# A change to a kernel

A Trainium2 kernel in Tile. Each change is traced through the code before it is run; then its result is given, and at the end why.

## The inputs

From the reference program:

~~~python
kernel_name = 'mk_sandwich_d1_jaxref_r4_e9ebc0'
_drawn_inputs = setup_inputs
def setup_inputs(seed: int=0):
    np.random.seed(seed)
    _w = jnp.asarray
    def _L0_attn_setup():
        import jax, jax.numpy as jnp
        import numpy as np
        B, S, HIDDEN = (2, 512, 1024)
        TP = 2
        PART = HIDDEN // TP
        NUM_HEADS = 16 // TP
        HEAD_DIM = PART // NUM_HEADS
        MASKED_BIAS = -10000.0
        key = jax.random.key(seed)
        k_x, k_wq, k_bq, k_wo, k_bo = jax.random.split(key, 5)
        x = jax.random.normal(k_x, (B, S, HIDDEN), dtype=jnp.float32)
        w_qkv = jax.random.normal(k_wq, (3 * PART, HIDDEN), dtype=jnp.float32) * 0.02
        b_qkv = jax.random.normal(k_bq, (3 * PART,), dtype=jnp.float32) * 0.02
        w_o = jax.random.normal(k_wo, (HIDDEN, PART), dtype=jnp.float32) * 0.02
        b_o = jax.random.normal(k_bo, (HIDDEN,), dtype=jnp.float32) * 0.02
        return {'x': x, 'w_qkv': w_qkv, 'b_qkv': b_qkv, 'w_o': w_o, 'b_o': b_o}
    _L0_attn_in = _L0_attn_setup()
    def _L0_ffn_setup():
        import jax, jax.numpy as jnp
        import numpy as np
        RANKS = (8, 16, 32, 64)
        TOPK = 1
        SCALING = 1.0 / 4
        key = jax.random.key(seed)
        ks = jax.random.split(key, 7)
        D_IN, D_OUT, MAX_R, N_RANKS = (1024, 1024, 64, len(RANKS))
        B_, S_ = (4, 512)
        return {'hidden_states': jax.random.normal(ks[0], (B_, S_, D_IN), jnp.float32), 'W': jax.random.normal(ks[1], (D_OUT, D_IN), jnp.float32) * 0.02, 'b': jax.random.normal(ks[2], (D_OUT,), jnp.float32) * 0.02, 'A': jax.random.normal(ks[3], (MAX_R, D_IN), jnp.float32) * 0.02, 'B': jnp.zeros((D_OUT, MAX_R), jnp.float32) + jax.random.normal(ks[4], (D_OUT, MAX_R), jnp.float32) * 0.02, 'gate_w': jax.random.normal(ks[5], (N_RANKS, D_IN), jnp.float32) * 0.02, 'gate_b': jax.random.normal(ks[6], (N_RANKS,), jnp.float32) * 0.02}
    _L0_ffn_in = _L0_ffn_setup()
    _d = {'L0_attn_x': _L0_attn_in['x'], 'L0_attn_w_qkv': _L0_attn_in['w_qkv'], 'L0_attn_b_qkv': _L0_attn_in['b_qkv'], 'L0_attn_w_o': _L0_attn_in['w_o'], 'L0_attn_b_o': _L0_attn_in['b_o'], 'L0_ffn_W': _L0_ffn_in['W'], 'L0_ffn_b': _L0_ffn_in['b'], 'L0_ffn_A': _L0_ffn_in['A'], 'L0_ffn_B': _L0_ffn_in['B'], 'L0_ffn_gate_w': _L0_ffn_in['gate_w'], 'L0_ffn_gate_b': _L0_ffn_in['gate_b']}
    _x0 = _d['L0_attn_x']
    _d['L0_attn_x'] = jax.random.normal(jax.random.fold_in(jax.random.key(seed), 1), (8, 512, 1024), dtype=_x0.dtype)
    del _x0
    return _d
def setup_inputs(seed=0):
    import zlib
    import numpy as np
    out = dict(_drawn_inputs(seed))
    spreads = {}
    factors = {'L0_ffn_b': 3.238, 'L0_ffn_gate_b': 22.242}
    for name, (base, spread) in spreads.items():
        noise = np.random.default_rng([zlib.crc32(name.encode()), seed]).standard_normal(out[name].shape)
        drawn = base * np.exp(spread * noise) if base else spread * noise
        out[name] = jnp.asarray(drawn.astype(out[name].dtype))
    for name, factor in factors.items():
        out[name] = (out[name] * factor).astype(out[name].dtype)
    return out
~~~

## The kernel

This version passes the check below.

~~~python
from contextlib import ExitStack
import concourse.bass as bass
import concourse.tile as tile
from concourse import mybir, bass_isa
from concourse._compat import with_exitstack
F32 = mybir.dt.float32
F16 = mybir.dt.float16
I32 = mybir.dt.int32
AF = mybir.ActivationFunctionType
ALU = mybir.AluOpType
AX = mybir.AxisListType
PSUM = bass.MemoryType.PSUM
DRAM = bass.MemoryType.DRAM
EPS = 1e-5
BIG = 1e30
TINY = 2.0 ** -20
@with_exitstack
def kernel_body(
    ctx: ExitStack,
    tc: tile.TileContext,
    x: bass.AP,
    wqkv: bass.AP,
    bqkv: bass.AP,
    wo: bass.AP,
    bo: bass.AP,
    wf: bass.AP,
    bf: bass.AP,
    ag: bass.AP,
    bl: bass.AP,
    gb: bass.AP,
    jinv: bass.AP,
    rinv: bass.AP,
    out: bass.AP,
):
    nc = tc.nc
    P = 128
    NB, S, D = x.shape
    NT = S // P
    KC = D // P
    NP = 4
    R = 64
    G = 4
    cp = ctx.enter_context(tc.tile_pool(name="const", bufs=1))
    wp = ctx.enter_context(tc.tile_pool(name="wts", bufs=1))
    fp = ctx.enter_context(tc.tile_pool(name="f4", bufs=1))
    hp = ctx.enter_context(tc.tile_pool(name="half", bufs=1))
    sp = ctx.enter_context(tc.tile_pool(name="small", bufs=4))
    dp = ctx.enter_context(tc.tile_pool(name="dram", bufs=1, space=DRAM))
    pmm = ctx.enter_context(tc.tile_pool(name="pmm", bufs=3, space=PSUM))
    ps2 = ctx.enter_context(tc.tile_pool(name="ps2", bufs=2, space=PSUM))
    pav = ctx.enter_context(tc.tile_pool(name="pav", bufs=1, space=PSUM))
    uid = [0]
    def T(pool, shape, dt, tag, bufs=None):
        uid[0] += 1
        kw = {} if bufs is None else {"bufs": bufs}
        return pool.tile(shape, dt, tag=tag, name=f"{tag}_{uid[0]}", **kw)
    cols = cp.tile([P, 192], F32, tag="cols", name="cols")
    ncol = [0]
    def C(shape, dt, name):
        if len(shape) == 2 and shape[1] <= 12:
            ncol[0] += shape[1]
            assert ncol[0] <= 192
            return cols[:, ncol[0] - shape[1] : ncol[0]]
        return cp.tile(shape, dt, tag=name, name=name)
    def small(w, tag):
        return T(sp, [P, w], F32, tag)
    S_STEP, AV_LAG = 20, 64
    V, A, G_, PE, SY = nc.vector, nc.scalar, nc.gpsimd, nc.tensor, nc.sync
    mask = C([P, S], F32, "mask")
    G_.memset(mask, 0.0)
    G_.affine_select(
        out=mask[:, S - P :], in_=mask[:, S - P :], pattern=[[-1, P]],
        compare_op=ALU.is_ge, fill=-BIG, base=0, channel_multiplier=1,
    )
    bq_raw = C([P, 12], F32, "bq_raw")
    SY.dma_start(out=bq_raw, in_=bqkv)
    bq_abs = C([P, 12], F32, "bq_abs")
    V.tensor_scalar(bq_abs, bq_raw, -1.0, None, ALU.mult)
    V.tensor_tensor(bq_abs, bq_abs, bq_raw, ALU.max)
    V.tensor_scalar(bq_abs, bq_abs, 2.0 ** -10, None, ALU.mult)
    mhalf = C([P, 1], F32, "mhalf")
    G_.memset(mhalf, -0.5)
    def pow2(m, pref):
        n = m.shape[1]
        r = C([P, n], F32, pref + "_r")
        G_.partition_all_reduce(r, m, P, bass_isa.ReduceOp.max)
        V.tensor_scalar(r, r, TINY, None, ALU.max)
        p = C([P, n], F32, pref + "_p")
        V.tensor_scalar(p.bitcast(I32), r.bitcast(I32), 0x7F800000, None, ALU.bitwise_and)
        i = C([P, n], F32, pref + "_i")
        V.tensor_scalar(i.bitcast(I32), p.bitcast(I32), -1, 254 << 23, ALU.mult, ALU.add)
        return p, i
    def absmax(dst, src):
        V.tensor_reduce(dst, src, AX.X, ALU.max, apply_absolute_value=True)
    def split(dst_hi, dst_lo, src, scale):
        A.activation(dst_hi, src, AF.Copy, scale=scale)
        V.scalar_tensor_tensor(dst_lo, src, scale, dst_hi, ALU.mult, ALU.subtract)
    w = {}
    def new_weights():
        w["A"] = T(wp, [P, 2, KC, S], F16, "wA")
        w["B"] = T(wp, [P, 2, 4, KC, P], F16, "wB")
        w["C"] = T(wp, [P, 2, 4, KC, P], F16, "wC")
    new_weights()
    w["O"] = T(wp, [P, 2, NP, D], F16, "wO")
    bq = C([P, 8], F32, "bq")
    esc = C([P, NP], F32, "esc")
    nesc = C([P, NP], F32, "nesc")
    bv = C([P, NP], F32, "bv")
    qk_p, qk_s, vs = {}, {}, {}
    def load_x(b, t):
        xt = T(fp, [P, D], F32, "f4", 4)
        SY.dma_start(out=xt, in_=x[b, t * P : (t + 1) * P, :])
        return xt
    def load_chunk(c):
        st = T(fp, [P, KC, P], F32, "f4", 4)
        SY.dma_start(out=st, in_=wqkv[c])
        return st
    def chunk_max(dst, st, c):
        absmax(dst, st.rearrange("p a b -> p (a b)"))
        V.tensor_tensor(dst, dst, bq_abs[:, c : c + 1], ALU.max)
    def split_qk(c, st):
        pair, isk = c % 4, c // 4
        wt = w["B"] if pair < 2 else w["C"]
        n = (pair % 2) * 2 + isk
        split(wt[:, 0, n], wt[:, 1, n], st, qk_s[c])
    def split_v(j, st):
        split(
            w["A"][:, 0, :, j * P : (j + 1) * P], w["A"][:, 1, :, j * P : (j + 1) * P], st, vs["s"]
        )
    def prep_qk(c):
        pair, isk = c % 4, c // 4
        st = load_chunk(c)
        m = C([P, 1], F32, f"m_{c}")
        chunk_max(m, st, c)
        p, i = pow2(m, f"w{c}")
        qk_s[c] = C([P, 1], F32, f"sw_{c}")
        V.tensor_scalar(qk_s[c], i, 4.0, None, ALU.mult)
        V.tensor_scalar(bq[:, c : c + 1], bq_raw[:, c : c + 1], i, 8.0, ALU.mult, ALU.mult)
        split_qk(c, st)
        qk_p[c] = p
        if isk:
            V.tensor_scalar(esc[:, pair : pair + 1], p, qk_p[pair], 1.0 / 64, ALU.mult, ALU.mult)
            V.tensor_scalar(nesc[:, pair : pair + 1], esc[:, pair : pair + 1], -1.0, None, ALU.mult)
    def prep_v():
        m4 = C([P, 4], F32, "m_v4")
        sts = []
        for j in range(4):
            st = load_chunk(8 + j)
            chunk_max(m4[:, j : j + 1], st, 8 + j)
            sts.append(st)
        m = C([P, 1], F32, "m_v")
        V.tensor_reduce(m, m4, AX.X, ALU.max)
        p, i = pow2(m, "wv")
        vs["i"] = i
        vs["s"] = C([P, 1], F32, "sw_v")
        V.tensor_scalar(vs["s"], i, 4.0, None, ALU.mult)
        V.tensor_scalar(bv, bq_raw[:, 8:12], i, 8.0, ALU.mult, ALU.mult)
        for j in range(4):
            split_v(j, sts[j])
    def reload_weights():
        new_weights()
        for c in range(8):
            split_qk(c, load_chunk(c))
        for j in range(4):
            split_v(j, load_chunk(8 + j))
    bo_s = C([P, D], F32, "bo_s")
    eps_a = C([P, 1], F32, "eps_a")
    def prep_o():
        m4 = C([P, 4], F32, "m_o4")
        for j in range(4):
            st = T(fp, [P, D], F32, "f4", 4)
            SY.dma_start(out=st, in_=wo[j])
            absmax(m4[:, j : j + 1], st)
        m = C([P, 1], F32, "m_o")
        V.tensor_reduce(m, m4, AX.X, ALU.max)
        p, i = pow2(m, "wo")
        sc = C([P, 1], F32, "sw_o")
        V.tensor_scalar(sc, i, 2.0 ** 13, None, ALU.mult)
        for j in range(4):
            st = T(fp, [P, D], F32, "f4", 4)
            SY.dma_start(out=st, in_=wo[j])
            split(w["O"][:, 0, j, :], w["O"][:, 1, j, :], st, sc)
        sa = C([P, 1], F32, "sa")
        V.tensor_scalar(sa, sc, vs["i"], 8.0, ALU.mult, ALU.mult)
        SY.dma_start(out=bo_s, in_=bo.partition_broadcast(P))
        V.tensor_scalar(bo_s, bo_s, sa, None, ALU.mult)
        V.tensor_scalar(eps_a, sa, sa, EPS, ALU.mult, ALU.mult)
    def ln_stats(halves, eps, mul):
        st6 = T(sp, [P, 2, 6], F32, "st6")
        for k, h in enumerate(halves):
            V.bn_stats(st6[:, k, :], h)
        mv = small(2, "mv")
        V.bn_aggr(mv, st6)
        v = small(1, "lnv")
        if isinstance(eps, float):
            G_.tensor_scalar(v, mv[:, 1:2], eps, None, ALU.add)
        else:
            G_.tensor_tensor(v, mv[:, 1:2], eps, ALU.add)
        y = small(1, "lny")
        G_.tensor_tensor(y, v, mhalf, ALU.pow)
        t = small(1, "lnt")
        G_.tensor_tensor(t, y, y, ALU.mult)
        G_.tensor_tensor(t, t, v, ALU.mult)
        G_.tensor_scalar(t, t, -0.5 * mul, 1.5 * mul, ALU.mult, ALU.add)
        rstd = small(1, "rstd")
        G_.tensor_tensor(rstd, y, t, ALU.mult)
        return mv[:, 0:1], rstd
    def ln_split_T(xt, XT, t, mul):
        mean, rstd = ln_stats((xt[:, : D // 2], xt[:, D // 2 :]), EPS, mul)
        V.tensor_scalar(xt, xt, mean, rstd, ALU.subtract, ALU.mult)
        hl = T(hp, [P, 2, D], F16, "hl", 2)
        A.copy(hl[:, 0, :], xt)
        G_.tensor_tensor(hl[:, 1, :], xt, hl[:, 0, :], ALU.subtract)
        for s in range(2):
            SY.dma_start_transpose(out=XT[:, s, :, t * P : (t + 1) * P], in_=hl[:, s, :])
    def new_XT():
        return T(hp, [P, 2, KC, S], F16, "XT", 2)
    x1 = [[T(dp, [P, D], F32, f"x1_{b}_{t}") for t in range(NT)] for b in range(NB)]
    PASSES = ((0, 0), (0, 1), (1, 0))
    def mm(ps, lhsT, rhs, start, stop):
        tc.keep_in_program_order(PE.matmul(ps, lhsT=lhsT, rhs=rhs, start=start, stop=stop))
    def mm3(ps, lhs, rhs, n):
        for k in range(n):
            for j, (a, b) in enumerate(PASSES):
                mm(ps, lhs(a, k), rhs(b, k), k == 0 and j == 0, k == n - 1 and j == 2)
                yield
    def v_block(st, t):
        XT = st["XT"]
        ps = T(pmm, [P, S], F32, "mm")
        yield from mm3(
            ps, lambda a, k: XT[:, a, k, t * P : (t + 1) * P], lambda b, k: w["A"][:, b, k, :], KC
        )
        vt = T(hp, [P, 2, S], F16, "v", 6)
        A.copy(vt[:, 0, :], ps)
        V.tensor_tensor(vt[:, 1, :], ps, vt[:, 0, :], ALU.subtract)
        st["v"][t] = vt
    def qk_chunk(st, c):
        pair, isk = c % 4, c // 4
        XT = st["XT"]
        wt = w["B"] if pair < 2 else w["C"]
        n = (pair % 2) * 2 + isk
        ps = T(pmm, [P, S], F32, "mm")
        yield from mm3(ps, lambda a, k: wt[:, a, n, k, :], lambda b, k: XT[:, b, k, :], KC)
        o = T(hp, [P, 2, S], F16, "qk", 6)
        A.activation(o[:, 0, :], ps, AF.Identity, bias=bq[:, c : c + 1])
        V.scalar_tensor_tensor(o[:, 1, :], ps, bq[:, c : c + 1], o[:, 0, :], ALU.add, ALU.subtract)
        st["qk"][c] = o
    def softmax_block(st, pair, i, full=None):
        q, k = st["qk"][pair], st["qk"][4 + pair]
        n = NT if full else i + 1
        L = n * P
        s = T(ps2, [P, 2, S], F32, "s")
        for j, (a, b) in enumerate(PASSES):
            for h in range(2):
                r = slice(h * 64, h * 64 + 64)
                mm(s[:, h, :L], q[r, a, i * P : (i + 1) * P], k[r, b, :L], j == 0, j == 2)
        rmax = small(2, "rmax")
        nb = st["nb"][:, pair, i, :]
        rsum = small(2, "rsum")
        rr = small(2, "rr")
        pe = []
        for h in range(2):
            e = T(fp, [P, S], F32, "e", 4)
            if full:
                keep, drop, fill = full
                c0 = S - P - i * P
                V.tensor_tensor(e, s[:, h, :], keep[:, c0 : c0 + S], ALU.mult)
                V.scalar_tensor_tensor(
                    e, drop[:, c0 : c0 + S], fill[:, pair : pair + 1], e, ALU.mult, ALU.add
                )
                V.tensor_reduce(rmax[:, h : h + 1], e, AX.X, ALU.max)
            else:
                V.tensor_tensor_reduce(
                    out=e[:, :L], in0=s[:, h, :L], in1=mask[:, S - L :], scale=1.0, scalar=-3e38,
                    op0=ALU.add, op1=ALU.max, accum_out=rmax[:, h : h + 1],
                )
            pe.append(e)
        V.tensor_scalar(nb, rmax, nesc[:, pair : pair + 1], None, ALU.mult)
        for h in range(2):
            A.activation(
                pe[h][:, :L], pe[h][:, :L], AF.Exp, bias=nb[:, h : h + 1],
                scale=esc[:, pair : pair + 1], accum_out=rsum[:, h : h + 1],
            )
        V.reciprocal(rr, rsum)
        V.tensor_scalar(rr, rr, 1024.0, None, ALU.mult)
        hl = T(hp, [P, NT, 2, 2, P], F16, "phl", 2)
        for h in range(2):
            e3 = pe[h][:, :L].rearrange("p (j f) -> p j f", f=P)
            A.activation(hl[:, :n, h, 0, :], e3, AF.Copy, scale=rr[:, h : h + 1])
            V.scalar_tensor_tensor(
                hl[:, :n, h, 1, :], e3, rr[:, h : h + 1], hl[:, :n, h, 0, :],
                ALU.mult, ALU.subtract,
            )
        PT = T(hp, [P, NT, 2, 2, P], F16, "PT", 4)
        SY.dma_start_transpose(
            out=PT[:, :n].rearrange("p j h s t -> p (j h s) t"),
            in_=hl[:, :n].rearrange("p j h s f -> p (j h s f)"),
        )
        st["PT"][pair, i] = PT
    def av_block(st, pair, i, full=None):
        n = NT if full else i + 1
        if i == 0:
            st["av"] = T(pav, [P, S], F32, "av")
        av, PT = st["av"], st["PT"].pop((pair, i))
        for j in range(n):
            for m, (a, b) in enumerate(PASSES):
                for h in range(2):
                    c0 = pair * P + h * 64
                    mm(
                        av[h * 64 : h * 64 + 64, i * P : (i + 1) * P],
                        st["v"][j][:, a, c0 : c0 + 64], PT[:, j, h, b, :],
                        j == 0 and m == 0, j == n - 1 and m == 2,
                    )
        if i == NT - 1:
            v32 = T(fp, [P, S], F32, "v32", 1)
            A.activation(v32, av, AF.Identity, bias=bv[:, pair : pair + 1], scale=2.0 ** -10)
            VT = T(hp, [P, 2, S], F16, "VT", 6)
            V.tensor_copy(VT[:, 0, :], v32)
            G_.tensor_tensor(VT[:, 1, :], v32, VT[:, 0, :], ALU.subtract)
            st["VT"][pair] = VT
    def o_block(st, b, t):
        a32 = T(fp, [P, D], F32, "a32", 2)
        ps = [T(pmm, [P, S], F32, "mm") for _ in range(2)]
        ts = slice(t * P, (t + 1) * P)
        for p in range(NP):
            for j, (pa, pb) in enumerate(PASSES):
                for h in range(2):
                    mm(
                        ps[h], st["VT"][p][:, pa, ts], w["O"][:, pb, p, h * S : (h + 1) * S],
                        p == 0 and j == 0, p == NP - 1 and j == 2,
                    )
                    yield
        for h in range(2):
            V.tensor_tensor(
                a32[:, h * S : (h + 1) * S], ps[h], bo_s[:, h * S : (h + 1) * S], ALU.add
            )
        mean, rstd = ln_stats((a32[:, :S], a32[:, S:]), eps_a, 1.0)
        xr = T(fp, [P, D], F32, "xr", 2)
        SY.dma_start(out=xr, in_=x[b, ts, :])
        V.tensor_scalar(a32, a32, mean, rstd, ALU.subtract, ALU.mult)
        G_.tensor_tensor(a32, a32, xr, ALU.add)
        SY.dma_start(out=x1[b][t], in_=a32)
    def ln1(st, b, t):
        ln_split_T(load_x(b, t), st["XT"], t, 2.0)
    def max_f():
        m8 = C([P, 8], F32, "m_f8")
        mx = C([P, 5], F32, "m_f")
        for j in range(8):
            st = T(fp, [P, D], F32, "f4", 4)
            SY.dma_start(out=st, in_=wf[j // 4, j % 4])
            absmax(m8[:, j : j + 1], st)
        V.tensor_reduce(mx[:, 0:1], m8, AX.X, ALU.max)
        st = T(fp, [P, KC, R + G], F32, "f4", 4)
        SY.dma_start(out=st, in_=ag)
        V.tensor_reduce(mx[:, 1:2], st[:, :, :R], AX.XY, ALU.max, apply_absolute_value=True)
        V.tensor_reduce(mx[:, 2:3], st[:, :, R:], AX.XY, ALU.max, apply_absolute_value=True)
        st = T(fp, [P, D], F32, "f4", 4)
        SY.dma_start(out=st, in_=bl)
        absmax(mx[:, 3:4], st)
        st = T(fp, [P, D], F32, "f4", 4)
        SY.dma_start(out=st, in_=bf.partition_broadcast(P))
        absmax(mx[:, 4:5], st)
        return pow2(mx, "wf")
    f = {}
    def scales_f():
        p, i = max_f()
        sw = C([P, 1], F32, "sw_f")
        u = C([P, 1], F32, "su_f")
        V.tensor_scalar(sw, i[:, 0:1], 2.0 ** 14, None, ALU.mult)
        V.tensor_scalar(u, i[:, 1:2], i[:, 3:4], 2.0 ** 13, ALU.mult, ALU.mult)
        V.tensor_tensor(sw, sw, u, ALU.min)
        V.tensor_scalar(u, i[:, 4:5], 2.0 ** 23, None, ALU.mult)
        V.tensor_tensor(sw, sw, u, ALU.min)
        f["w"] = sw
        f["a"] = C([P, 1], F32, "sa_f")
        V.tensor_scalar(f["a"], i[:, 1:2], 2.0 ** 10, None, ALU.mult)
        f["g"] = C([P, 1], F32, "sg_f")
        V.tensor_scalar(f["g"], i[:, 2:3], 2.0 ** 10, None, ALU.mult)
        f["gi"] = C([P, 1], F32, "sgi_f")
        V.tensor_scalar(f["gi"], p[:, 2:3], 2.0 ** -15, None, ALU.mult)
        f["b"] = C([P, 1], F32, "sb_f")
        V.tensor_scalar(f["b"], p[:, 1:2], sw, 2.0, ALU.mult, ALU.mult)
        f["bias"] = C([P, 1], F32, "sbias_f")
        V.tensor_scalar(f["bias"], sw, 2.0 ** -9, None, ALU.mult)
        sf = C([P, 1], F32, "sf_f")
        V.tensor_scalar(sf, sw, 32.0, None, ALU.mult)
        f["eps"] = C([P, 1], F32, "eps_f")
        V.tensor_scalar(f["eps"], sf, sf, EPS, ALU.mult, ALU.mult)
        f["gb"] = C([P, NT, G], F32, "gb_f")
        for t in range(NT):
            SY.dma_start(out=f["gb"][:, t, :], in_=gb.partition_broadcast(P))
        f["jinv"] = C([P, R], F32, "jinv_f")
        SY.dma_start(out=f["jinv"], in_=jinv.partition_broadcast(P))
        f["rinv"] = C([P, G], F32, "rinv_f")
        SY.dma_start(out=f["rinv"], in_=rinv.partition_broadcast(P))
    ONE = 2.0 ** 14
    def prep_fx():
        n = KC * (R + G)
        AG = C([P, 2, KC, R + G], F16, "AG")
        B1 = C([P, D], F16, "B1")
        B2 = C([P, D], F16, "B2")
        st = T(fp, [P, KC, R + G], F32, "f4", 4)
        SY.dma_start(out=st, in_=ag)
        split(AG[:, 0, :, :R], AG[:, 1, :, :R], st[:, :, :R], f["a"])
        split(AG[:, 0, :, R:], AG[:, 1, :, R:], st[:, :, R:], f["g"])
        st = T(fp, [P, D], F32, "f4", 4)
        SY.dma_start(out=st, in_=bl)
        A.activation(B1, st, AF.Copy, scale=f["b"])
        G_.memset(B2, 0.0)
        V.scalar_tensor_tensor(B2[:R], st[:R], f["b"][:R], B1[:R], ALU.mult, ALU.subtract)
        st = T(fp, [P, D], F32, "f4", 4)
        SY.dma_start(out=st[64:65, :], in_=bf)
        SY.dma_start(out=st[96:97, :], in_=bf)
        bh = T(hp, [P, D], F16, "hl", 2)
        A.activation(B2[64:65, :], st[64:65, :], AF.Copy, scale=f["bias"][64:65])
        A.activation(bh[96:97, :], st[96:97, :], AF.Copy, scale=f["bias"][96:97])
        V.scalar_tensor_tensor(
            B2[96:97, :], st[96:97, :], f["bias"][96:97], bh[96:97, :], ALU.mult, ALU.subtract
        )
        f.update(AG=AG, B1=B1, B2=B2)
    def prep_f(h):
        wt = T(wp, [P, 2, KC, S], F16, "wA" if h == 0 else "wB")
        for j in range(4):
            st = T(fp, [P, 2, S], F32, "f4", 4)
            SY.dma_start(out=st, in_=wf[h, j].rearrange("p (a o) -> p a o", a=2))
            split(wt[:, 0, 2 * j : 2 * j + 2, :], wt[:, 1, 2 * j : 2 * j + 2, :], st, f["w"])
        f["W", h] = wt
    def ln2(st, b, t):
        xt = T(fp, [P, D], F32, "f4", 4)
        SY.dma_start(out=xt, in_=x1[b][t])
        ln_split_T(xt, st["XT"], t, 32.0)
    def route(st):
        XT = st["XT"]
        ps = T(pav, [P, NT, R + G], F32, "av")
        for t in range(NT):
            for _ in mm3(
                ps[:, t, :], lambda a, k: XT[:, a, k, t * P : (t + 1) * P],
                lambda b, k: f["AG"][:, b, k, :], KC,
            ):
                pass
        g = T(sp, [P, NT, G], F32, "g")
        V.scalar_tensor_tensor(g, ps[:, :, R:], f["gi"], f["gb"], ALU.mult, ALU.add)
        mx = small(NT, "gmx")
        V.tensor_reduce(mx, g, AX.X, ALU.max)
        V.tensor_tensor(g, g, mx.unsqueeze(2).to_broadcast([P, NT, G]), ALU.is_ge)
        V.tensor_tensor(g, g, f["rinv"].unsqueeze(1).to_broadcast([P, NT, G]), ALU.mult)
        iv = small(NT, "giv")
        V.tensor_reduce(iv, g, AX.X, ALU.max)
        xa = T(fp, [P, NT, R], F32, "e", 4)
        V.tensor_tensor(
            xa, f["jinv"].unsqueeze(1).to_broadcast([P, NT, R]),
            iv.unsqueeze(2).to_broadcast([P, NT, R]), ALU.is_gt,
        )
        V.scalar_tensor_tensor(xa, ps[:, :, :R], 2.0 ** -11, xa, ALU.mult, ALU.mult)
        xh = T(hp, [P, 2, NT, P], F16, "phl", 2)
        A.copy(xh[:, 0, :, :R], xa)
        V.tensor_tensor(xh[:, 0, :, R:], xa, xh[:, 0, :, :R], ALU.subtract)
        A.copy(xh[:, 1, :, :R], xa)
        G_.memset(xh[:, 1, :, R:], 0.0)
        G_.memset(xh[:, 1, :, 64:65], ONE)
        G_.memset(xh[:, 1, :, 96:97], ONE)
        XA = T(hp, [P, 2, NT, P], F16, "qk", 6)
        SY.dma_start_transpose(
            out=XA.rearrange("p s t c -> p (s t) c"), in_=xh.rearrange("p s t c -> p (s t c)")
        )
        st["XA"] = XA
    def f_block(st, b, t):
        XT, XA = st["XT"], st["XA"]
        y = T(ps2, [P, 2, S], F32, "s")
        ts = slice(t * P, (t + 1) * P)
        for k in range(KC):
            for j, (pa, pb) in enumerate(PASSES):
                for h in range(2):
                    mm(y[:, h, :], XT[:, pa, k, ts], f["W", h][:, pb, k, :], k == 0 and j == 0, False)
                    yield
        for s, bm in enumerate((f["B1"], f["B2"])):
            for h in range(2):
                mm(y[:, h, :], XA[:, s, t, :], bm[:, h * S : (h + 1) * S], False, s == 1)
                yield
        mean, rstd = ln_stats((y[:, 0, :], y[:, 1, :]), f["eps"], 1.0)
        nmr = small(1, "nmr")
        V.tensor_scalar(nmr, mean, rstd, -1.0, ALU.mult, ALU.mult)
        xr = T(fp, [P, D], F32, "xr", 2)
        SY.dma_start(out=xr, in_=x1[b][t])
        o = T(fp, [P, D], F32, "a32", 2)
        for h in range(2):
            A.activation(o[:, h * S : (h + 1) * S], y[:, h, :], AF.Identity, bias=nmr, scale=rstd)
        G_.tensor_tensor(o, o, xr, ALU.add)
        SY.dma_start(out=out[b, ts, :], in_=o)
    def new_state():
        return dict(XT=new_XT(), v={}, qk={}, PT={}, VT={})
    GRP = 24
    fillers = []
    clock = [0]
    start = {}
    inserts = []
    def add(key, n, gen):
        start[key] = clock[0]
        fillers.append((clock[0], gen))
        clock[0] += n
    def at(time, fn):
        inserts.append((time, len(inserts), fn))
    sa, sf = {}, {}
    def begin_a(b):
        sa[b] = new_state()
        sa[b]["nb"] = nb_all[:, b]
    def begin_f(b):
        sf[b] = dict(XT=new_XT())
    nb_all = C([P, NB, NP, NT, 2], F32, "nb_all")
    def gv(b, t):
        return lambda: v_block(sa[b], t)
    def gq(b, c):
        return lambda: qk_chunk(sa[b], c)
    def go(b, t):
        return lambda: o_block(sa[b], b, t)
    def gf(b, t):
        return lambda: f_block(sf[b], b, t)
    for b in range(NB):
        def qk(p):
            add(("q", b, p), GRP, gq(b, p))
            add(("k", b, p), GRP, gq(b, 4 + p))
        def vv(*ts):
            for t in ts:
                add(("v", b, t), GRP, gv(b, t))
        def oo(*ts):
            for t in ts:
                if b > 0:
                    add(("o", b - 1, t), GRP, go(b - 1, t))
        qk(0); vv(0, 1); qk(1); vv(2, 3); qk(2); oo(0, 1); qk(3); oo(2, 3)
    ffn = [(b, t) for b in range(NB) for t in range(NT)]
    for b, t in ffn[:2]:
        add(("f", b, t), 52, gf(b, t))
    for t in range(NT):
        add(("o", NB - 1, t), GRP, go(NB - 1, t))
    for b, t in ffn[2:]:
        add(("f", b, t), 52, gf(b, t))
    ts_, tav = -100, -100
    for b in range(NB):
        for p in range(NP):
            for i in range(NT):
                ts_ = max(ts_ + S_STEP, start["k", b, p] + GRP + 8)
                at(ts_, lambda b=b, p=p, i=i: softmax_block(sa[b], p, i))
                tav = max(tav + 8, ts_ + AV_LAG, start["v", b, i] + GRP + 8)
                at(tav, lambda b=b, p=p, i=i: av_block(sa[b], p, i))
    for b in range(1, NB):
        t0 = start["q", b - 1, 0]
        n = start["q", b, 0] - t0
        at(t0 + n // 8, lambda b=b: begin_a(b))
        for t in range(NT):
            at(t0 + n // 8 + t * n // 5, lambda b=b, t=t: ln1(sa[b], b, t))
    t0 = start["v", NB - 1, 3] - 24
    at(t0, lambda: begin_f(0))
    for t in range(NT):
        at(t0 + 30 * t, lambda t=t: ln2(sf[0], 0, t))
    t0 = start["v", NB - 1, 3] + GRP
    at(t0, lambda: prep_f(0))
    at(t0 + 24, lambda: prep_f(1))
    at(start["f", 0, 0] - 1, lambda: route(sf[0]))
    for b in range(1, NB):
        t0 = start["f", b - 1, 0] if b > 1 else start["f", 0, 2] - 60
        at(t0, lambda b=b: begin_f(b))
        for t in range(NT):
            at(t0 + 1 + 40 * t, lambda b=b, t=t: ln2(sf[b], b, t))
        at(start["f", b - 1, 3] + 26, lambda b=b: route(sf[b]))
    t0 = start["q", min(1, NB - 1), 0]
    at(t0, prep_o)
    at(t0 + 100, scales_f)
    at(t0 + 200, prep_fx)
    begin_a(0)
    prep_qk(0)
    for t in range(NT):
        ln1(sa[0], 0, t)
    prep_qk(4)
    prep_v()
    for c in (1, 5, 2, 6, 3, 7):
        prep_qk(c)
    inserts.sort(key=lambda z: z[:2])
    pos = 0
    for t0, gen in fillers:
        now = t0
        while pos < len(inserts) and inserts[pos][0] <= now:
            inserts[pos][2]()
            pos += 1
        for _ in gen():
            now += 1
            while pos < len(inserts) and inserts[pos][0] <= now:
                inserts[pos][2]()
                pos += 1
    assert pos == len(inserts)
def kernel(
    L0_attn_x, L0_attn_w_qkv, L0_attn_b_qkv, L0_attn_w_o, L0_attn_b_o, L0_ffn_W, L0_ffn_b,
    L0_ffn_A, L0_ffn_B, L0_ffn_gate_w, L0_ffn_gate_b,
):
    import numpy as _np
    import concourse.bacc as _bacc
    import concourse.tile as _tile
    from concourse import mybir as _mybir
    from concourse.bass_utils import run_bass_kernel_spmd as _run
    c = _np.ascontiguousarray
    x = c(L0_attn_x)
    nb, s, d = x.shape
    f32 = x.dtype
    lay = {
        "x": x,
        "wqkv": c(L0_attn_w_qkv.reshape(12, 128, 8, 128).transpose(0, 3, 2, 1)),
        "bqkv": c(L0_attn_b_qkv.reshape(12, 128).transpose(1, 0)),
        "wo": c(L0_attn_w_o.transpose(1, 0).reshape(4, 128, d)),
        "bo": c(L0_attn_b_o.reshape(1, d)),
        "wf": c(
            L0_ffn_W.reshape(2, 512, 4, 2, 128).transpose(0, 2, 4, 3, 1).reshape(2, 4, 128, d)
        ),
        "bf": c(L0_ffn_b.reshape(1, d)),
        "ag": c(
            _np.concatenate([L0_ffn_A, L0_ffn_gate_w], 0).reshape(68, 8, 128).transpose(2, 1, 0)
        ),
        "bl": c(_np.concatenate([L0_ffn_B.transpose(1, 0)] * 2, 0)),
        "gb": c(L0_ffn_gate_b.reshape(1, 4)),
        "jinv": (1.0 / (_np.arange(64) + 0.5)).astype(f32).reshape(1, 64),
        "rinv": (1.0 / _np.array([8, 16, 32, 64])).astype(f32).reshape(1, 4),
    }
    nc = _bacc.Bacc("TRN2", target_bir_lowering=False, num_devices=1, dynamic_dma_scratch_size=1024)
    arrays, args = {}, []
    for name, a in lay.items():
        arrays[f"in_{name}_dram"] = a
        args.append(
            nc.dram_tensor(
                f"in_{name}_dram", a.shape, _mybir.dt.from_np(a.dtype), kind="ExternalInput"
            ).ap()
        )
    args.append(
        nc.dram_tensor("out_0_dram", (nb, s, d), _mybir.dt.from_np(f32), kind="ExternalOutput").ap()
    )
    with _tile.TileContext(nc) as tc:
        kernel_body(tc, *args)
    r = _run(nc, [arrays], core_ids=[0])
    return r.results[0]["out_0_dram"]
~~~

## The check

Each version is built for the chip and then run in the instruction-level simulator with its race detector on. The run must end, and the outputs must be finite and agree with the reference within bounds. A version can fail by a data race, a semaphore race, a deadlock, NaN or inf, wrong values, a read of memory that it has not written, or a refusal by the build. The simulator fills memory that was never written with NaN and refuses most reads of bytes that still belong to an earlier tile. Tile gives a tile its slot at its first write; tiles of one tag take their slots in the order in which the code first writes them, while other ready work may be reordered; a deadlock over slots is found when the kernel is built.

## Change 1, to the kernel above

~~~diff
--- before.py
+++ after.py
@@ -64,7 +64,7 @@
         return cp.tile(shape, dt, tag=name, name=name)
     def small(w, tag):
         return T(sp, [P, w], F32, tag)
-    S_STEP, AV_LAG = 20, 64
+    S_STEP, AV_LAG, K_LAG, NF0 = 20, 64, 16, 3
     V, A, G_, PE, SY = nc.vector, nc.scalar, nc.gpsimd, nc.tensor, nc.sync
     mask = C([P, S], F32, "mask")
     G_.memset(mask, 0.0)
@@ -528,17 +528,17 @@
                     add(("o", b - 1, t), GRP, go(b - 1, t))
         qk(0); vv(0, 1); qk(1); vv(2, 3); qk(2); oo(0, 1); qk(3); oo(2, 3)
     ffn = [(b, t) for b in range(NB) for t in range(NT)]
-    for b, t in ffn[:2]:
+    for b, t in ffn[:NF0]:
         add(("f", b, t), 52, gf(b, t))
     for t in range(NT):
         add(("o", NB - 1, t), GRP, go(NB - 1, t))
-    for b, t in ffn[2:]:
+    for b, t in ffn[NF0:]:
         add(("f", b, t), 52, gf(b, t))
     ts_, tav = -100, -100
     for b in range(NB):
         for p in range(NP):
             for i in range(NT):
-                ts_ = max(ts_ + S_STEP, start["k", b, p] + GRP + 8)
+                ts_ = max(ts_ + S_STEP, start["k", b, p] + GRP + K_LAG)
                 at(ts_, lambda b=b, p=p, i=i: softmax_block(sa[b], p, i))
                 tav = max(tav + 8, ts_ + AV_LAG, start["v", b, i] + GRP + 8)
                 at(tav, lambda b=b, p=p, i=i: av_block(sa[b], p, i))
~~~

### Trace

1. Hunks in order.
 - Constants: adds `K_LAG` 16 and `NF0` 3. Both are plain integers.
 - Filler order: f(0,2) now precedes the four last `o` blocks. This touches tags `s` (2 slots), `mm`, `a32` and `xr`, plus `start["f",0,2]`, which times `begin_f(1)` and `ln2` for batch 1.
 - Softmax start: k start + 40 in place of + 32. This moves softmax and AV inserts against `qk`, `v`, `PT`, `VT`, `av` and `s`.

2. Filler times. Batch 0 covers 0..288 and later bases are 288+384(b-1), so batch 7 starts at 2592 and ends at 2976. The tail was f00 2976, f01 3028, o(7) 3080..3176, f02 3176, f03 3228. It is now f00 2976, f01 3028, f02 3080, o(7) 3132, 3156, 3180, 3204, f03 3228. From f03 on nothing moves.

3. Softmax times.
 - Batch 0: p0 64..124, p1 160..220, p2 256..316, p3 336..396.
 - Batch 1: p0 416..476, p3 656..716.
 - From batch 2: base+64, +160, +256, +352, each with steps of 20.
 - Batch 7, p3: 2944, 2964, 2984, 3004, with AV at 3008, 3028, 3048, 3068.
 Does o(7,0) look up `st["VT"][p]` too early? It starts at 3132, after 3068. For batch 0, AV ends at 460 and o(0,0) starts at 528.

4. Does a softmax read `st["qk"]` before it exists? A K chunk has 24 yields and its tail follows, while the first softmax is at k start + 40. Slots: around 312 pairs 2, 3 and the new q0 are live, five tiles of six; at steady state at most three are. The later softmax fits.

5. `v`, six slots. Batch 0's four tiles live until av(0,3,3), formerly 452 and now 460. Batch 1's v0 and v1 write at 360 and 384, filling six. v(1,2) ends at 456 and `A.copy(vt[:, 0, :], ps)` is a seventh tile, now requested before the AV that frees one. Is that a cycle? PE goes on with four matmuls of v(1,3), then av(0,3,3). Those four need a third `mm` slot, freed by k1's evacuation, whose code precedes that copy. av(0,3,3) needs its PT, produced by the softmax at 396, also earlier. Neither needs v(1,2)'s copy, so this is a short stall. At the next boundary AV ends at 780 and v(2,2) writes at 840.

6. `VT`, six slots. From batch 2, pair 2's VT comes at base+380, while the previous batch's four are read until base+384. The wait is for the rest of an `o` block. That block's remaining matmuls do not need this VT.

7. `av`, one slot. `at(start["f", 0, 0] - 1, ...)` puts `route(sf[0])` at 2975. av(7,2,3) is at 2592+316+64 = 2972 and av(7,3,0) at 3008. Route falls between two accumulation tiles, by three ticks. Its slot needs only `A.activation(v32, av, ...)`, which does not wait for VT: v32 was released by pair 1, whose VT was the sixth. route(sf[1]) at 3254 is after 3068.

8. `s`, two slots of two banks. f00's `y` is first written from 2976 and lives to its tail at 3028. Formerly one softmax (2996) fell inside f00; now 2984 and 3004 both do. `keep_in_program_order` forces both into f00's matmul stream. If slots rotated strictly, 2984 would take one and 3004 would need y's, a deadlock. Tile, however, allocates from a pool of free slots: 3004 takes the slot released by 2984, whose only readers are the two `V.tensor_tensor_reduce` calls on `s[:, h, :L]`. These need no later matmul. f01's y then takes whichever is free.

9. `PT`, four slots: 2944, 2964, 2984 and 3004 are live when AV 3008 frees the first. The gap of 64 against steps of 20 keeps four.

10. f02 early. It reads `XT` of sf[0] (ln2 at 2736..2826), `XA` from route at 2975, and `f["W", h]` prepared at 2784 and 2808, after the last v and pair-1 reads of tags wA and wB. x1[0] was stored by batch 1's `o` fillers.

11. `begin_f(1)` moves from 3116 to 3020, ln2 to 3021, 3061, 3101, 3141. Its XT is the third after sa[7] and sf[0], so it takes sa[7]'s slot, last read by k3 ending at 2928. x1[1] was stored long before. Route at 3254 and f(1,0) at 3280 follow. x1[7] is stored from 3156, well before batch 7's ln2. Transposes all stay on `SY`, so the crossbar hazard between two streams that the Trainium skill's DMA page describes does not arise.

12. Weighing: only order changes, so values and space stay. The riskiest new access is the softmax at 3004 writing an `s` slot while f00's `y` is open; the reduction `out=e[:, :L], in0=s[:, h, :L]` of the softmax at 2984 frees the other slot and closes it. Next is v(1,2) waiting for av(0,3,3), without a cycle. The forecast is a pass, with a slot deadlock as the remaining risk.

Verdict before the run: it passes the check (chance of passing: 84 in 100).

### Result

The version passed the check.

## Why change 1 passed

A near version deadlocked:

~~~text
DeadlockException: Deadlock detected!
Tile f4_2100_11588 (needed by I-11589, InstDMACopy from kernel.py::430) is waiting for a slot of tag 'f4' of pool 'f4' (bufs=4); all of that tag's slots are held by f4_2012_11091, f4_2040_11204, f4_2056_11290, f4_2074_11378.
Tile av_1943_10584 (needed by I-10585, InstMatmult from kernel.py::221) is waiting for a slot of tag 'av' of pool 'pav' (bufs=1); all of that tag's slots are held by av_1912_10409.
Tile xr_1996_11018 (needed by I-11019, InstDMACopy from kernel.py::484) is waiting for a slot of tag 'xr' of pool 'f4' (bufs=2); all of that tag's slots are held by xr_1956_10719, xr_1984_10882.
[cut]
~~~

From that version to this one:

~~~diff
--- before.py
+++ after.py
@@ -65,5 +65,5 @@
     def small(w, tag):
         return T(sp, [P, w], F32, tag)
-    S_STEP, AV_LAG = 20, 64
+    S_STEP, AV_LAG, K_LAG, NF0 = 20, 64, 16, 3
     V, A, G_, PE, SY = nc.vector, nc.scalar, nc.gpsimd, nc.tensor, nc.sync
     mask = C([P, S], F32, "mask")
@@ -529,9 +529,9 @@
         qk(0); vv(0, 1); qk(1); vv(2, 3); qk(2); oo(0, 1); qk(3); oo(2, 3)
     ffn = [(b, t) for b in range(NB) for t in range(NT)]
-    for b, t in ffn[:2]:
+    for b, t in ffn[:NF0]:
         add(("f", b, t), 52, gf(b, t))
     for t in range(NT):
         add(("o", NB - 1, t), GRP, go(NB - 1, t))
-    for b, t in ffn[2:]:
+    for b, t in ffn[NF0:]:
         add(("f", b, t), 52, gf(b, t))
     ts_, tav = -100, -100
@@ -539,5 +539,5 @@
         for p in range(NP):
             for i in range(NT):
-                ts_ = max(ts_ + S_STEP, start["k", b, p] + GRP + 24)
+                ts_ = max(ts_ + S_STEP, start["k", b, p] + GRP + K_LAG)
                 at(ts_, lambda b=b, p=p, i=i: softmax_block(sa[b], p, i))
                 tav = max(tav + 8, ts_ + AV_LAG, start["v", b, i] + GRP + 8)
~~~

The place most easily broken is tag `av`, `bufs=1`. `at(start["f", 0, 0] - 1, lambda: route(sf[0]))` fires at 2975 and writes its own `av` tile. Batch 7, pair 2 must by then have issued its fourth AV block, because only `if i == NT - 1` emits the `v32` read that ends that tile.

With `K_LAG` 16, k2 starts at 2808, so softmaxes stand at 2848, 2868, 2888, 2908 and AV blocks at 2912, 2932, 2952, 2972. Route follows by three ticks; pair 3 opens its tile at 3008.

With `+ 24`, the softmaxes are at 2856 to 2916 and the last AV block at 2980, after route. `keep_in_program_order` holds route's matmuls before that block's: route needs the slot, and the slot needs the later block. The message fits: `av_1943_10584`, needed by a matmul, waits while `av_1912_10409` holds the only slot; counting the `T` calls in order, 1943 is route's tile and 1912 is the tile of batch 7, pair 2. The `f4` and `xr` waits are likely consequences.

The rule comes from the code and the message. `NF0` leaves `start["f", 0, 0]` at 2976, so it does not remove this cycle; `NF0` alone was not run.

On a chip. No chip run of this version is shown, and a pass in the simulator leaves that open.

The trace in hindsight. The forecast was right. Step 7 decided it: 2972, 2975 and 3008 recount correctly.
Step 5, "freed by k1's evacuation", is false: with three `mm` slots, k1 and v(1,2) may hold two, and v(1,3) needs the one that q1's evacuation frees; there is still no cycle.
Step 6, "The wait is for the rest of an `o` block", is false: the seventh VT needs only one slot, and `VT[0]` of the previous batch is last read by the final block's first six matmuls, ending at base+366, before base+380.
Step 12 put the `s` slots first, though the three-tick `av` margin was the tighter place. The result settles its doubt about a slot deadlock.

To carry over. When a lag shifts blocks that accumulate into a single-slot PSUM tile under forced matmul order, recompute where each other user of that tag is inserted, and check that it falls after the last block and evacuation of the open tile.
